# A change to a kernel

A Trainium2 kernel in Tile for eight cores. Each change is traced through the code before it is run; then its result is given, and at the end why.

## The inputs

From the reference program:

~~~python
kernel_name = 'mk_adj_ffn_d2_adj_r2_6b20e5'
~~~

The reference program's inputs, by name, type and shape, before any split over the cores:

~~~text
x: bfloat16 [16, 512, 256]
adj: bfloat16 [16, 512, 512]
L0_gnn_W1: bfloat16 [256, 256]
L0_gnn_b1: bfloat16 [256]
L0_gnn_W2: bfloat16 [256, 256]
L0_gnn_b2: bfloat16 [256]
L0_gnn_W3: bfloat16 [256, 256]
L0_gnn_b3: bfloat16 [256]
L0_ffn_Wr: bfloat16 [8, 256]
L0_ffn_br: bfloat16 [8]
L0_ffn_W1: bfloat16 [8, 256, 512]
L0_ffn_b1: bfloat16 [8, 512]
L0_ffn_W2: bfloat16 [8, 512, 256]
L0_ffn_b2: bfloat16 [8, 256]
L1_gnn_Wp: bfloat16 [8, 256, 32]
L1_gnn_bp: bfloat16 [8, 32]
L1_gnn_C: bfloat16 [8, 32, 32]
L1_ffn_gate_w: bfloat16 [64, 256]
L1_ffn_w1: bfloat16 [64, 256, 128]
L1_ffn_w3: bfloat16 [64, 256, 128]
L1_ffn_w2: bfloat16 [64, 128, 256]
L1_ffn_sw1: bfloat16 [256, 256]
L1_ffn_sw3: bfloat16 [256, 256]
L1_ffn_sw2: bfloat16 [256, 256]
~~~

## The kernel

This version passes the check below. Parts that the changes do not touch are left out, as marked.

~~~python
from collections import defaultdict
from contextlib import ExitStack
from itertools import chain
import concourse.bass as bass
import concourse.tile as tile
from concourse import mybir
from concourse.replica_groups import get_cc_xor_peer_info
from concourse.kernels.custom_comms.mesh import tile_mesh_allgather_device
F32 = mybir.dt.float32
BF16 = mybir.dt.bfloat16
I32 = mybir.dt.int32
ALU = mybir.AluOpType
ACT = mybir.ActivationFunctionType
AX = mybir.AxisListType
GROUPS = [list(range(8))]
MAGIC = 12582912.0
NBLK = 80
NSLOT = 64 * NBLK
UNITS = (4, 2)
DUMP = 100000.0
ROW = 258
LAG = 6.0
def input_shard_spec():
    return {}
def kernel(tc, ins, outs):
    nc = tc.nc
    pid = nc.partition_id()
    es = ExitStack()
    with es:
        W = es.enter_context(tc.tile_pool(name="W", bufs=1))
        sb = es.enter_context(tc.tile_pool(name="sb", bufs=2))
        ps = es.enter_context(tc.tile_pool(name="ps", bufs=3, space=bass.MemoryType.PSUM))
        pS = es.enter_context(tc.tile_pool(name="pS", bufs=2, space=bass.MemoryType.PSUM))
        dr = es.enter_context(tc.tile_pool(name="dr", bufs=1, space=bass.MemoryType.DRAM))
        def psf(shape, name):
            return ps.tile(shape, F32, name=name, tag="g")
        def psb(shape, name):
            return ps.tile(shape, BF16, name=name, tag="g")
        xin, adjr = [], []
        for g in range(2):
            xi = W.tile([128, 4, 256], BF16, name=f"xin{g}")
            xin.append(xi)
        for g in range(2):
            ar = sb.tile([128, 8, 2, 256], BF16, name="every", bufs=2)
            adjr.append(ar[:, 0:4].rearrange("p a b c -> p a (b c)"))
        def load_x(g):
            nc.sync.dma_start(
                out=xin[g][:],
                in_=ins["x"][bass.ds(pid + 8 * g, 1), :, :].rearrange("o (t p) d -> p (o t) d", p=128),
            )
        def load_adj(g):
            nc.sync.dma_start(
                out=adjr[g],
                in_=ins["adj"][bass.ds(pid + 8 * g, 1), :, :].rearrange("o (t p) d -> p (o t) d", p=128),
            )
        load_x(0)
        load_adj(0)
        gW1 = W.tile([128, 2, 256], BF16, name="gW1")
        gW2 = W.tile([128, 2, 256], BF16, name="gW2")
        gW3 = W.tile([128, 2, 256], BF16, name="gW3")
        rows = W.tile([1, 520], BF16, name="rows")
        brow = W.tile([38, 128], BF16, name="brow")
        b2e = W.tile([8, 256], BF16, name="b2e")
        rin = W.tile([72, 256], BF16, name="rin")
        Wp = W.tile([128, 2, 256], BF16, name="Wp")
        Craw = W.tile([128, 2, 32], BF16, name="Craw")
        s13 = W.tile([128, 2, 2, 256], BF16, name="s13")
        s2 = W.tile([128, 2, 256], BF16, name="s2")
        nc.scalar.dma_start(out=gW1[:], in_=ins["L0_gnn_W1"][:, :].rearrange("(p k) h -> p k h", k=2))
        nc.scalar.dma_start(out=brow[0:2, :], in_=ins["L0_gnn_b1"][:].rearrange("(a b) -> a b", b=128))
        nc.scalar.dma_start(out=brow[2:4, :], in_=ins["L0_gnn_b2"][:].rearrange("(a b) -> a b", b=128))
        nc.scalar.dma_start(out=brow[4:36, :], in_=ins["L0_ffn_b1"][:, :].rearrange("e (a b) -> (e a) b", b=128))
        nc.scalar.dma_start(out=brow[36:38, :], in_=ins["L1_gnn_bp"][:, :].rearrange("(a h) j -> a (h j)", a=2))
        nc.sync.dma_start(out=gW2[:], in_=ins["L0_gnn_W2"][:, :].rearrange("(k p) h -> p k h", k=2))
        nc.sync.dma_start(out=gW3[:], in_=ins["L0_gnn_W3"][:, :].rearrange("(k p) h -> p k h", k=2))
        nc.sync.dma_start(out=rows[:, 0:256], in_=ins["L0_gnn_b3"][:].unsqueeze(0))
        nc.sync.dma_start(out=rin[64:72, :], in_=ins["L0_ffn_Wr"][:, :])
        nc.sync.dma_start(out=rin[0:64, :], in_=ins["L1_ffn_gate_w"][:, :])
        nc.sync.dma_start(out=Craw[:], in_=ins["L1_gnn_C"][:, :, :].rearrange("(a h) j k -> (h j) a k", a=2))
        load_x(1)
        load_adj(1)
        nc.sync.dma_start(out=rows[:, 512:520], in_=ins["L0_ffn_br"][:].unsqueeze(0))
        nc.sync.dma_start(out=b2e[:], in_=ins["L0_ffn_b2"][:, :])
        nc.sync.dma_start(out=rows[:, 256:512], in_=ins["L1_gnn_bp"][:, :].rearrange("h j -> (h j)").unsqueeze(0))
        for k in range(2):
            nc.sync.dma_start(
                out=Wp[:, k, :].rearrange("p (h j) -> p h j", h=8),
                in_=ins["L1_gnn_Wp"][:, :, :].rearrange("h (p k) j -> k p h j", k=2)[k],
            )
        nc.sync.dma_start(out=s13[:, 0], in_=ins["L1_ffn_sw1"][:, :].rearrange("(p k) h -> p k h", k=2))
        nc.sync.dma_start(out=s13[:, 1], in_=ins["L1_ffn_sw3"][:, :].rearrange("(p k) h -> p k h", k=2))
        nc.sync.dma_start(out=s2[:], in_=ins["L1_ffn_sw2"][:, :].rearrange("(k p) d -> p k d", p=128))
        wcat = dr.tile([64, 3, 128, 256], BF16, name="wcat")
        pieces = [(4 * q, w) for q in range(16) for w in range(3)]
        def copy_weights(n):
            for _ in range(n):
                q, w = pieces.pop(0)
                src = ins["L1_ffn_" + ("w1", "w3", "w2")[w]][q : q + 4].rearrange("e a b -> e (a b)")
                last_c[:] = [nc.sync.dma_start(out=wcat[q : q + 4, w].rearrange("e p f -> e (p f)"), in_=src)]
        last_c = []
        copy_weights(13)
        identf = W.tile([128, 128], F32, name="identf")
        nc.gpsimd.memset(identf[:], 0.0)
        nc.gpsimd.affine_select(
            out=identf[:], in_=identf[:], compare_op=ALU.not_equal, fill=1.0, base=0,
            pattern=[[-1, 128]], channel_multiplier=1,
        )
        ident = W.tile([128, 128], BF16, name="ident")
        nc.vector.tensor_copy(out=ident[:], in_=identf[:])
        ones = W.tile([128, 128], BF16, name="ones")
        nc.vector.memset(ones[:], 1.0)
        onesf = W.tile([128, 128], F32, name="onesf")
        nc.gpsimd.memset(onesf[:], 1.0)
        tri = W.tile([128, 128], BF16, name="tri")
        nc.gpsimd.affine_select(
            out=tri[:], in_=onesf[:], compare_op=ALU.is_gt, fill=0.0, base=0,
            pattern=[[1, 128]], channel_multiplier=-1,
        )
        hmask = W.tile([128, 4, 32], BF16, name="hmask")
        nc.gpsimd.affine_select(
            out=hmask[:], in_=onesf[:].rearrange("p (a b) -> p a b", a=4), compare_op=ALU.is_ge, fill=0.0, base=0,
            pattern=[[-32, 4], [0, 32]], channel_multiplier=1,
        )
        nc.gpsimd.affine_select(
            out=hmask[:], in_=hmask[:], compare_op=ALU.is_ge, fill=0.0, base=31,
            pattern=[[32, 4], [0, 32]], channel_multiplier=-1,
        )
        iotp = W.tile([NBLK, 1], F32, name="iotp")
        nc.gpsimd.iota(iotp[:], pattern=[[0, 1]], base=0, channel_multiplier=1,
                       allow_small_or_imprecise_dtypes=True)
        rtri = W.tile([128, 8, 8], F32, name="rtri")
        nc.gpsimd.affine_select(
            out=rtri[:], in_=onesf[:, 0:64].rearrange("p (a b) -> p a b", a=8), compare_op=ALU.is_gt, fill=0.0,
            base=0, pattern=[[1, 8], [-1, 8]], channel_multiplier=0,
        )
        before = W.tile([128, 8], F32, name="before")
        nc.gpsimd.dma_start(out=before[:], in_=rtri[:, bass.ds(pid, 1), :].rearrange("p o r -> p (o r)"))
        iot8 = W.tile([128, 8], F32, name="iot8")
        nc.gpsimd.iota(iot8[:], pattern=[[1, 8]], base=0, channel_multiplier=0, allow_small_or_imprecise_dtypes=True)
        iotd = W.tile([128, 8], F32, name="iotd")
        nc.gpsimd.iota(iotd[:], pattern=[[128, 8]], base=0, channel_multiplier=1,
                       allow_small_or_imprecise_dtypes=True)
        nhalf = W.tile([128, 8], F32, name="nhalf")
        nc.gpsimd.memset(nhalf[:], -0.5)
        ebase = W.tile([128, 8], F32, name="ebase")
        nc.gpsimd.memset(ebase[:], 2.718281828459045)
        zero = W.tile([128, 2 * ROW], BF16, name="zero")
        nc.vector.memset(zero[:], 0.0)
        scratch = [dr.tile([512 * UNITS[g] + 1024, ROW], BF16, name=f"scr{g}") for g in range(2)]
        scrf = dr.tile([NSLOT + 1024, ROW], BF16, name="scrf")
        iott = W.tile([128, 512], BF16, name="iott")
        iotc = W.tile([128, 4], F32, name="iotc")
        def zero_fill(eng, buf, n):
            for i in range(0, n, 2560):
                m = min(2560, n - i)
                eng.dma_start(
                    out=buf[i : i + m, :].rearrange("(a p b) d -> p a (b d)", p=128, b=2),
                    in_=zero[:].unsqueeze(1).broadcast_to([128, m // 256, 2 * ROW]),
                )
        pb = psb([128, 38], "pb")
        nc.tensor.transpose(pb[:], brow[:], ident[0:38, 0:38])
        bcol = W.tile([128, 38], F32, name="bcol")
        nc.vector.tensor_copy(out=bcol[:], in_=pb[:])
        b1col = W.tile([128, 8, 4], F32, name="b1col")
        nc.vector.tensor_copy(out=b1col[:], in_=pb[:, 4:36].rearrange("p (e k) -> p e k", e=8))
        pr = psb([128, 2, 72], "pr")
        for k in range(2):
            nc.tensor.transpose(pr[:, k, :], rin[:, k::2], ident[0:72, 0:72])
        rT = W.tile([128, 2, 72], BF16, name="rT")
        nc.vector.tensor_copy(out=rT[:], in_=pr[:])
        Cbd0 = W.tile([128, 2, 4, 32], BF16, name="Cbd0")
        for a in range(2):
            nc.vector.tensor_tensor(
                out=Cbd0[:, a], in0=hmask[:], in1=Craw[:, a, :].unsqueeze(1).broadcast_to([128, 4, 32]), op=ALU.mult
            )
        pc = psb([128, 2, 128], "pc")
        for a in range(2):
            nc.tensor.transpose(pc[:, a, :], Cbd0[:, a].rearrange("p a b -> p (a b)"), ident[:])
        Cbd = W.tile([128, 2, 128], BF16, name="Cbd")
        nc.vector.tensor_copy(out=Cbd[:], in_=pc[:])
        everyc = [W.tile([128, 8, 64], F32, name=f"everyc{g}") for g in range(2)]
        last_pow = []
        left = W.tile([128, 64], F32, name="left")
        def layernorm(x, g, pool=False):
            st = sb.tile([128, 4, 6], F32, name="lnst", tag="lnst")
            mv = sb.tile([128, 4, 2], F32, name="lnmv", tag="lnmv")
            for t in range(4):
                nc.vector.bn_stats(out=st[:, t], in_=x[:, t])
                nc.vector.bn_aggr(out=mv[:, t], in_=st[:, t])
            ve = sb.tile([128, 4], F32, name="lnve", tag="lnve")
            nc.vector.tensor_scalar(out=ve[:], in0=mv[:, :, 1], scalar1=1e-5, scalar2=None, op0=ALU.add)
            rs = sb.tile([128, 4], F32, name="lnrs", tag="lnrs")
            if pool:
                last_pow.append(nc.gpsimd.tensor_tensor(out=rs[:], in0=ve[:], in1=nhalf[:, 0:4], op=ALU.pow))
            else:
                nc.vector.tensor_scalar(
                    out=rs[:].bitcast(I32), in0=ve[:].bitcast(I32), scalar1=-0.5, scalar2=1597463007.0,
                    op0=ALU.mult, op1=ALU.add,
                )
                nc.vector.tensor_scalar(out=ve[:], in0=ve[:], scalar1=-0.5, scalar2=None, op0=ALU.mult)
                for _ in range(2):
                    sq = sb.tile([128, 4], F32, name="lnsq")
                    nc.vector.tensor_tensor(out=sq[:], in0=rs[:], in1=rs[:], op=ALU.mult)
                    nc.vector.tensor_tensor(out=sq[:], in0=sq[:], in1=ve[:], op=ALU.mult)
                    nc.vector.scalar_tensor_tensor(
                        out=rs[:], in0=sq[:], scalar=1.5, in1=rs[:], op0=ALU.add, op1=ALU.mult
                    )
            xn = sb.tile([128, 4, ROW], BF16, name="xn", tag=f"xn{g}", bufs=1)
            for t in range(4):
                nc.vector.tensor_scalar(
                    out=xn[:, t, 0:256], in0=x[:, t], scalar1=mv[:, t, 0:1], scalar2=rs[:, t : t + 1],
                    op0=ALU.subtract, op1=ALU.mult,
                )
            return xn
        def transp(xn, g, bufs=1, act=False):
            xT = sb.tile([128, 2, 512], BF16, name="xT", tag=f"xT{g}", bufs=bufs)
            pt = psb([128, 2, 512], "pt")
            for t in range(4):
                for k in range(2):
                    nc.tensor.transpose(pt[:, k, 128 * t : 128 * t + 128], xn[:, t, k:256:2], ident[:])
            if act:
                nc.scalar.copy(out=xT[:], in_=pt[:])
            else:
                nc.vector.tensor_copy(out=xT[:], in_=pt[:])
            return xT
        def graph(g):
            xT = transp(layernorm(xin[g], g, True), g)
            yield
            adjT = sb.tile([128, 4, 512], BF16, name="adjT", tag=f"adjT{g}", bufs=1)
# ... lines 230 to 239 left out
            x1 = sb.tile([128, 4, 256], F32, name="x1", tag=f"x1{g}", bufs=1)
            for li, (w, bi) in enumerate(((gW1, 0), (gW2, 2), (gW3, None))):
                sup = sb.tile([128, 4, 256], BF16, name="sup", tag=f"sup{g}", bufs=1)
# ... lines 243 to 252 left out
                if li < 2:
                    xT = sb.tile([128, 2, 512], BF16, name="xT", tag=f"xT{g}", bufs=1)
# ... lines 255 to 282 left out
            if g == 0:
                with tc.issue_after(last_pow[-1].ins):
# ... lines 285 to 289 left out
                    for q in range(2):
                        zero_fill(nc.gpsimd, scratch[q], 512 * UNITS[q])
            xT = transp(xn, g)
            yield
# ... lines 294 to 300 left out
            lg = sb.tile([128, 4, 8], F32, name="lg", tag=f"lg{g}", bufs=1)
            nc.vector.tensor_copy(out=lg[:], in_=pl[:])
            yield
            mx = sb.tile([128, 4, 8], F32, name="mx", tag=f"mx{g}", bufs=1)
            for t in range(4):
                nc.vector.max(out=mx[:, t], in_=lg[:, t])
            comb = sb.tile([128, 4, 8], F32, name="comb", tag=f"comb{g}", bufs=1)
            sel = sb.tile([128, 4, 8], BF16, name="sel")
# ... lines 309 to 316 left out
            act = sb.tile([128, 8], F32, name="act")
            nc.vector.tensor_reduce(out=act[:], in_=pn[:].rearrange("p t e -> p e t"), axis=AX.X, op=ALU.add)
            nc.vector.tensor_scalar(out=act[:], in0=act[:], scalar1=0.0, scalar2=None, op0=ALU.is_gt)
            cum = sb.tile([128, 8], F32, name="cum")
# ... lines 321 to 323 left out
            nact = sb.tile([1, 1], I32, name="nact", tag=f"nact{g}", bufs=1)
            nc.vector.tensor_copy(out=nact[:], in_=cum[0:1, 7:8])
            nc.vector.tensor_tensor(out=cum[:], in0=cum[:], in1=act[:], op=ALU.subtract)
            sel8 = sb.tile([128, 8, 8], F32, name="sel8", tag=f"sel8{g}", bufs=1)
# ... lines 328 to 334 left out
            eid = sb.tile([1, 8, 8], F32, name="eid")
# ... lines 336 to 338 left out
            eidf = sb.tile([1, 8], F32, name="eidf")
            nc.vector.tensor_reduce(out=eidf[:], in_=eid[:], axis=AX.X, op=ALU.add)
            eidi = sb.tile([1, 8], I32, name="eidi", tag=f"eidi{g}", bufs=1)
            nc.vector.tensor_copy(out=eidi[:], in_=eidf[:])
            yield
            df = sb.tile([128, 4, 8], F32, name="df")
# ... lines 345 to 347 left out
            th = sb.tile([128, 4, 8], F32, name="th")
            nc.scalar.activation(out=th[:], in_=df[:], func=ACT.Tanh, scale=0.5)
            dn = sb.tile([128, 4, 8], F32, name="dn")
            nc.vector.tensor_scalar(out=dn[:], in0=th[:], scalar1=1.0, scalar2=None, op0=ALU.add)
            nc.vector.reciprocal(out=dn[:], in_=dn[:])
            ex = sb.tile([128, 4, 8], F32, name="ex")
            nc.vector.tensor_scalar(out=ex[:], in0=dn[:], scalar1=2.0, scalar2=-1.0, op0=ALU.mult, op1=ALU.add)
            sm = sb.tile([128, 4], F32, name="sm")
# ... lines 356 to 362 left out
            combj = sb.tile([128, 8, 4], F32, name="combj", tag=f"combj{g}", bufs=1)
            prod = sb.tile([128, 8, 4, 8], F32, name="prod", bufs=1)
# ... lines 365 to 375 left out
            combT = sb.tile([8, 512], BF16, name="combT", tag=f"combT{g}", bufs=1)
# ... lines 377 to 388 left out
            def experts(js):
# ... lines 390 to 392 left out
                for j, er in zip(js, ers):
                    rare = js[0] > 0
                    ew = sb.tile([128, 2, 1024], BF16, name="ew", tag="ewr" if rare else "ew", bufs=1 if rare else 4)
                    eb = sb.tile([128, 4], F32, name="eb", tag="ebr" if rare else "eb", bufs=1 if rare else 4)
# ... lines 397 to 411 left out
                for j in js:
                    ew, eb = wl[j]
                    hT = [
                        sb.tile([128, 512], BF16, name="hT", tag="hTr" if rare else "hT", bufs=4 if rare else 6)
# ... lines 416 to 456 left out
            XpT = sb.tile([128, 2, 512], BF16, name="XpT", bufs=1)
            XcT = sb.tile([128, 2, 512], BF16, name="XcT", bufs=1)
            XpR = sb.tile([128, 4, 256], BF16, name="XpR", bufs=1)
# ... lines 460 to 486 left out
            for a in range(2):
                pav = ps.tile([128, 2, 256], F32, name="pav", bufs=1)
# ... lines 489 to 492 left out
                for mt in range(4):
                    for hp in range(2):
                        pS_ = pS.tile([128, 2, 512], F32, name="pS")
# ... lines 496 to 502 left out
                        sm_ = sb.tile([128, 2, 512], BF16, name="sm_")
# ... lines 504 to 507 left out
                        at = sb.tile([128, 2, 512], BF16, name="at")
# ... lines 509 to 518 left out
                nc.vector.scalar_tensor_tensor(
                    out=x3[:, :, 128 * a : 128 * a + 128], in0=pav, scalar=0.0,
                    in1=x2[:, :, 128 * a : 128 * a + 128], op0=ALU.max, op1=ALU.add,
                )
            yield 'gnn'
# ... lines 524 to 532 left out
            lg = sb.tile([128, 4, 64], F32, name="lg2", bufs=1)
            nc.vector.tensor_copy(out=lg[:], in_=pl[:])
            yield
            mx = sb.tile([128, 4, 8], F32, name="mx2", tag=f"mx2{g}", bufs=1)
            for t in range(4):
                nc.vector.max(out=mx[:, t], in_=lg[:, t])
            ev = sb.tile([128, 4, 2], F32, name="ev", tag=f"ev{g}", bufs=1)
            nc.vector.tensor_scalar(out=ev[:], in0=mx[:, :, 0:2], scalar1=-1.0, scalar2=None, op0=ALU.mult)
# ... lines 541 to 544 left out
            oh = sb.tile([128, 2, 4, 64], BF16, name="oh", tag=f"oh{g}", bufs=1)
# ... lines 546 to 549 left out
            ohs = sb.tile([128, 4, 64], BF16, name="ohs", tag=f"ohs{g}", bufs=1)
# ... lines 551 to 559 left out
            pos = sb.tile([128, 5, 64], F32, name="pos", tag=f"pos{g}", bufs=1)
# ... lines 561 to 567 left out
            with tc.issue_after(pc.ins):
                nc.vector.tensor_scalar(out=ev[:], in0=ev[:], scalar1=1.0, scalar2=None, op0=ALU.add)
                nc.vector.reciprocal(out=ev[:], in_=ev[:])
                ssum = sb.tile([128, 4], F32, name="ssum", tag=f"ssum{g}", bufs=1)
# ... lines 572 to 574 left out
                xe = [xn, sb.tile([128, 4, ROW], BF16, name="xe", tag=f"xe{g}", bufs=1)]
# ... lines 576 to 581 left out
            def shared():
                for a in range(2):
                    p1 = psf([128, 512], "p1" + "ab"[g])
                    p3 = psf([128, 512], "p3" + "ab"[g])
                    for w, pp in ((0, p1), (1, p3)):
                        for k in range(2):
                            nc.tensor.matmul(
                                pp[:], s13[:, w, k, 128 * a : 128 * a + 128], xT[:, k], start=(k == 0), stop=(k == 1)
                            )
                    swiglu(p1[:], p3[:], hs[:, a])
                    yield
            hs = sb.tile([128, 2, 512], BF16, name="hs", tag=f"hs{g}", bufs=1)
            res["hs", g] = shared()
            yield "m1"
            gsum = sb.tile([128, 8, 64], F32, name="gsum", bufs=1)
# ... lines 597 to 600 left out
            goff = sb.tile([128, 64], F32, name="goff", bufs=1)
            nc.vector.tensor_reduce(out=goff[:], in_=gsum[:].rearrange("p r e -> p e r"), axis=AX.X, op=ALU.add)
            nval = sb.tile([128, 64], F32, name="nval", tag=f"nval{g}", bufs=1)
# ... lines 604 to 609 left out
            nc.vector.scalar_tensor_tensor(
                out=nval[:], in0=nval[:], scalar=0.0, in1=tot, op0=ALU.max, op1=ALU.min
            )
            nbk = sb.tile([128, 64], F32, name="nbk", tag=f"nbk{g}", bufs=1)
# ... lines 614 to 617 left out
            bend = sb.tile([128, 64], F32, name="bend", tag=f"bend{g}", bufs=1)
# ... lines 619 to 621 left out
            cmp = sb.tile([NBLK, 64], F32, name="cmp", bufs=1)
            nc.vector.tensor_scalar(out=cmp[:], in0=bend[0:NBLK, :], scalar1=iotp[:], scalar2=None, op0=ALU.is_le)
            ebk = sb.tile([NBLK, 1], F32, name="ebk")
# ... lines 625 to 629 left out
            ebi = sb.tile([1, NBLK], I32, name="ebi", tag=f"ebi{g}", bufs=1)
            nc.vector.tensor_scalar(out=ebi[:], in0=pe[:], scalar1=63.0, scalar2=None, op0=ALU.min)
            yield
            base = sb.tile([128, 64], F32, name="base")
            nc.vector.tensor_tensor(out=base[:], in0=bend[:], in1=nbk[:], op=ALU.subtract)
            nc.vector.tensor_scalar(out=base[:], in0=base[:], scalar1=64.0, scalar2=None, op0=ALU.mult)
            sl = sb.tile([128, 4, 64], F32, name="sl", bufs=1)
# ... lines 637 to 645 left out
            slk = sb.tile([128, 8], F32, name="slk", tag=f"slk{g}", bufs=1)
            tmp = sb.tile([128, 2, 4, 64], F32, name="tmp", bufs=1)
# ... lines 648 to 654 left out
            def scatter(buf, lim):
                far = sb.tile([128, 8], F32, name="far")
                nc.vector.tensor_scalar(out=far[:], in0=iotd[:], scalar1=float(lim), scalar2=None, op0=ALU.add)
                inn = sb.tile([128, 8], F32, name="inn")
                nc.vector.tensor_scalar(out=inn[:], in0=slk[:], scalar1=float(lim), scalar2=None, op0=ALU.is_lt)
                dst = sb.tile([128, 8], F32, name="dst")
                nc.vector.tensor_tensor(out=dst[:], in0=slk[:], in1=far[:], op=ALU.subtract)
                nc.vector.tensor_tensor(out=dst[:], in0=dst[:], in1=inn[:], op=ALU.mult)
                sli = sb.tile([128, 8], I32, name="sli", tag=f"sli{g}", bufs=1)
                anchor["sli"] = nc.vector.tensor_tensor(out=sli[:], in0=dst[:], in1=far[:], op=ALU.add)
                prev_sc = []
                for k in range(2):
                    for t in range(4):
# ... lines 668 to 675 left out
                        prev_sc.append(sc.ins)
            lim = 512 * UNITS[g]
            scatter(scratch[g], lim)
            if g == 0:
# ... lines 680 to 686 left out
            def load_w(u):
                wov = sb.tile([128, 8, 768], BF16, name="wov", bufs=3)
# ... lines 689 to 701 left out
            def load_x(u, src):
                xs = sb.tile([128, 4, ROW], BF16, name="xs", bufs=3)
                nc.sync.dma_start(
                    out=xs[:], in_=src[512 * u : 512 * u + 512, :].rearrange("(b p) d -> p b d", p=128)
                )
                return xs
            def hidden(wov, sT):
                p13 = pS.tile([128, 2, 512], F32, name="pS")
# ... lines 710 to 718 left out
                hr = sb.tile([128, 512], BF16, name="hr")
                marks["hr"].append(swiglu(p13[:, 0], p13[:, 1], hr[:]))
                return hr
            def rows_of(u, wov, xs, hr):
                meta = sb.tile([128, 4, 2], F32, name="meta")
# ... lines 724 to 726 left out
                sel = sb.tile([128, 4, 512], BF16, name="selw", tag="ew", bufs=4)
# ... lines 728 to 732 left out
                yr = sb.tile([128, 4, 256], BF16, name="yr", bufs=2)
# ... lines 734 to 745 left out
            def add_start(last):
                acc = [
                    ps.tile([128, 2, 256], F32, name="pav", bufs=1),
# ... lines 749 to 757 left out
                        for a in range(2):
                            nc.tensor.matmul(
                                acc[h][:, n], hs[:, a, 128 * t : 128 * t + 128], s2[:, a], start=False, stop=False
                            )
                return acc
            def add_rows(acc, sel, yr, h, last):
                for b in range(4):
                    for n in range(2):
                        t = 2 * h + n
                        nc.tensor.matmul(
                            acc[h][:, n], sel[:, b, 128 * t : 128 * t + 128], yr[:, b],
                            start=False, stop=(last and b == 3 and n == 1),
                        )
            def load(m, n, src):
                both = [(load_w(u), load_x(u, src)) for u in range(min(m, n))]
                return [w for w, _ in both], [x for _, x in both]
            def units(n, src, ahead, out):
                ws, xs = ahead
                m = len(ws)
                hr = [None] * n
                part = x3
                def done(v):
                    r = rows_of(v, ws[v], xs[v], hr[v])
                    if v + m < n:
                        ws.append(load_w(v + m))
                        xs.append(load_x(v + m, src))
                    return r
                for u in range(n + 1):
                    if u < n:
                        sT = transp(xs[u], "s", 2, g == 0 and u > 1)
                        yield
                        hr[u] = hidden(ws[u], sT)
                        yield
                    if u % 2 == 1:
                        acc = add_start(u == n - 1)
                        first = done(u - 1)
                        yield
                    elif u > 0:
                        second = done(u - 1)
                        if u == n:
                            to = out
                        elif u == 2:
                            to = sb.tile([128, 4, 256], F32, name="part", bufs=1)
                        else:
                            to = part
                        for h in range(2):
                            add_rows(acc, *first, h, False)
                        for h in range(2):
                            add_rows(acc, *second, h, True)
                            r = slice(2 * h, 2 * h + 2)
                            nc.vector.tensor_tensor(out=to[:, r], in0=acc[h][:], in1=part[:, r], op=ALU.add)
                        part = to
                        yield
            ahead = load(3, UNITS[g], scratch[g])
            yield "ml"
            ot = sb.tile([128, 4, 256], BF16, name="ot", bufs=2)
            rout = units(UNITS[g], scratch[g], ahead, ot)
            res["rout", g] = rout
            if g == 0:
                for _ in range(2):
                    next(rout)
                    yield
                yield "u0"
            yield "m3"
            yield from rout
            yield "m4"
            def combine(ot, direct=False):
                es = []
                for h in range(2):
                    if g == 1:
                        every = sb.tile([128, 8, 768], BF16, name="wov", bufs=3)
                        every = every[:].rearrange("p a b -> p (a b)")[:, 0:4096]
                        every = every.rearrange("p (r t d) -> p r t d", r=8, t=2)
                    else:
                        every = sb.tile([128, 8, 2, 256], BF16, name="every", bufs=2)[:]
                    es.append((g, h, every))
                flat = [every.rearrange("p r t d -> p r (t d)") for _, _, every in es]
                if direct:
                    with tc.collective(replica_groups=GROUPS, shared_outs=flat, sems=2, stream=f"direct{g}") as cc:
                        for arm in tc.SwitchCoreId([mybir.EngineType.Pool], n=128):
                            rank = arm.logical % 8
                            to = [
                                get_cc_xor_peer_info(arm.logical - rank + r, r, node_id_4=arm.node_id_4)
                                for r in range(8)
                            ]
                            for h in range(2):
                                cc.remote_dma(
                                    flat[h][:, rank], ot[:, 2 * h : 2 * h + 2].rearrange("p t d -> p (t d)"),
                                    remote_sem=cc.sems[h], pid=to[rank].peer_pid,
                                    routing_id=to[rank].peer_routing_id, dma_engine_mask=to[rank].peer_dma_mask,
                                )
                            if rank == 0:
                                n = sum(bin(p.peer_dma_mask).count("1") for p in to)
                                for h in range(2):
                                    cc.wait_inc(cc.sems[h], n, acquire=[flat[h]])
                    return es
                with tc.collective(replica_groups=GROUPS, shared_outs=flat, sems=2, stream="rows") as cc:
                    incs = [
                        cc.remote_dma_broadcast_einops(
                            flat[h], ot[:, 2 * h : 2 * h + 2].rearrange("p t d -> p (t d)"),
                            remote_sem=cc.sems[h], repeat="R p f -> S p R f",
                        )
                        for h in range(2)
                    ]
                    for h in range(2):
                        cc.wait_inc(cc.sems[h], incs[h], acquire=[flat[h]])
                return es
            def rest():
                zero_fill(nc.sync, scrf, NSLOT)
                scatter(scrf, NSLOT)
                of = sb.tile([128, 4, 256], BF16, name="ot", bufs=2)
                for _ in units(NBLK // 8, scrf, load(2, NBLK // 8, scrf), of):
                    pass
                for e in combine(of):
                    store(*e)
            res[g] = (combine(ot, True), rest)
            yield "m5"
        def store(g, h, every, pin=False):
            for t in range(2):
                last_w[:] = [nc.sync.dma_start(
                    out=outs[0][8 * g : 8 * g + 8, 256 * h + 128 * t : 256 * h + 128 * t + 128, :].rearrange(
                        "r p d -> p r d"
                    ),
                    in_=every[:, :, t],
                )]
                if pin:
                    tc.keep_in_program_order(last_w[-1])
        def swiglu(p1, p3, out):
            th = sb.tile([128, 512], F32, name="swt")
            nc.scalar.activation(out=th[:], in_=p1, func=ACT.Tanh, scale=0.5)
            nc.vector.scalar_tensor_tensor(
                out=th[:], in0=th[:], scalar=1.0, in1=p1, op0=ALU.add, op1=ALU.mult
            )
            return nc.vector.tensor_tensor(out=out, in0=th[:], in1=p3, op=ALU.mult)
        last_w = []
        marks = defaultdict(list)
        anchor = {}
        def behind(mark, ins):
            if marks[mark]:
                tc.add_manual_dep(
                    ins.ins, marks[mark][-1].ins.name,
                    mybir.DependencyInfo(mybir.DependencyClass.NoSync, mybir.DependencyReason.DATA),
                    reason="after the units so far",
                )
        res = {}
        gens = [graph(0), graph(1)]
        def drive(q, upto):
            for lab in gens[q]:
                if lab == upto:
                    return
                yield
        def merge(a, b, ca, cb, lag=0.0):
            now, live = [0.0, lag], [a, b]
            while live:
                k = min(range(len(live)), key=lambda v: now[v])
                if next(live[k], "end") == "end":
                    del live[k], now[k]
                else:
                    now[k] += (ca if live[k] is a else cb)
        def alone(a):
            for _ in a:
                pass
        merge(chain(drive(0, "gcn"), drive(0, "fr"), drive(0, "ffn")), chain(drive(1, "gcn"), drive(1, "fr")), 1.1, 1.3, LAG)
        merge(drive(0, "gnn"), drive(1, "ffn"), 1.2, 1.0)
        merge(chain(drive(0, "m1"), drive(0, "m2"), drive(0, "ml")), drive(1, "gnn"), 0.5, 1.0)
        merge(drive(0, "u0"), drive(1, "m1"), 1.0, 1.0, 1.5)
        rout_a = res["rout", 0]
        with tc.issue_after(anchor["pos"].ins):
            for _ in range(2):
                next(rout_a)
            next(rout_a)
        alone(drive(1, "m2"))
        with tc.issue_after(anchor["sli"].ins), tc.issue_after(anchor["pm"].ins):
            alone(drive(0, "m3"))
            merge(drive(0, "m4"), chain(res["hs", 0], res["hs", 1]), 1.0, 1.0)
        marks["hrA"] = marks["hr"][-1:]
        alone(drive(1, "ml"))
        alone(drive(1, "m3"))
        alone(drive(1, "m4"))
        run = sb.tile([1, 16, 64], F32, name="run", tag="ew", bufs=4)
        nc.gpsimd.tensor_copy(out=run[:, 0], in_=everyc[0][0:1, 0])
        for r in range(1, 16):
            nc.gpsimd.tensor_tensor(
                out=run[:, r], in0=run[:, r - 1], in1=everyc[r // 8][0:1, r % 8], op=ALU.add
            )
        nb2 = sb.tile([1, 16, 64], F32, name="nb2", tag="ew", bufs=4)
        rm = nc.vector.tensor_scalar(out=run[:], in0=run[:], scalar1=512.0, scalar2=None, op0=ALU.min)
        behind("hr", rm)
        nc.vector.tensor_tensor(out=nb2[:, 1:16], in0=run[:, 1:16], in1=run[:, 0:15], op=ALU.subtract)
        nc.vector.tensor_copy(out=nb2[:, 0], in_=run[:, 0])
        nc.vector.tensor_scalar(
            out=nb2[:], in0=nb2[:], scalar1=1.0 / 64, scalar2=31.5 / 64, op0=ALU.mult, op1=ALU.add
        )
        nc.vector.tensor_scalar(out=nb2[:], in0=nb2[:], scalar1=MAGIC, scalar2=-MAGIC, op0=ALU.add, op1=ALU.add)
        nbs = sb.tile([1, 2, 8], F32, name="nbs", bufs=1)
        nc.vector.tensor_reduce(
            out=nbs[:].rearrange("p g r -> p (g r)"), in_=nb2[:], axis=AX.X, op=ALU.add
        )
        for g in range(2):
            nc.vector.tensor_scalar(
                out=nbs[:, g], in0=nbs[:, g], scalar1=float(-8 * UNITS[g]), scalar2=0.0, op0=ALU.add, op1=ALU.max
            )
        nbm = sb.tile([1, 1], F32, name="nbm", bufs=1)
        nc.vector.tensor_reduce(out=nbm[:], in_=nbs[:].rearrange("p g r -> p (g r)"), axis=AX.X, op=ALU.max)
        nbi = sb.tile([1, 1], I32, name="nbi", bufs=1)
        nc.vector.tensor_copy(out=nbi[:], in_=nbm[:])
        alone(drive(0, "m5"))
        alone(drive(1, "m5"))
        ea, rest_a = res[0]
        eb, rest_b = res[1]
        with tc.If(nc.sync.partition_id() == 0):
            for e in (*ea, *eb):
                store(*e, pin=True)
        nbr = nc.values_load(nbi[0:1, 0:1], min_val=0, max_val=79)
        with tc.If(nbr > 0):
            with tc.manual_schedule():
                rest_a()
                rest_b()
~~~

## The check

Each version is built for the chip and then run in the instruction-level simulator with its race detector on. The run must end, and the outputs must be finite and agree with the reference within bounds. A version can fail by a data race, a semaphore race, a deadlock, NaN or inf, wrong values, a read of memory that it has not written, or a refusal by the build. The simulator fills memory that was never written with NaN and refuses most reads of bytes that still belong to an earlier tile. Tile gives a tile its slot at its first write; tiles of one tag take their slots in the order in which the code first writes them, while other ready work may be reordered; a deadlock over slots is found when the kernel is built.

## Change 1, to the kernel above

~~~diff
--- before.py
+++ after.py
@@ -16,7 +16,7 @@
 MAGIC = 12582912.0
 NBLK = 80
 NSLOT = 64 * NBLK
-UNITS = (4, 2)
+UNITS = (2, 2)
 DUMP = 100000.0
 ROW = 258
 LAG = 6.0
~~~

### Trace

1. The diff has one hunk: `UNITS = (4, 2)` becomes `UNITS = (2, 2)`. It touches graph 0 only:
   - the rows of `scratch[0]`, the length of its zero fill and `lim`;
   - the prefetch count of `load(3, UNITS[g], ...)` (tags `wov`, `xs`);
   - the trip count `n` of `units`, with its `add_start(u == n - 1)`, `part` and `to = out`;
   - the threshold `float(-8 * UNITS[g])`.

2. Sizes. `scratch[0]` was 512*4+1024 = 3072 rows and is now 2048. `zero_fill(nc.gpsimd, scratch[q], 512 * UNITS[q])` runs with n = 1024: one trip, m = 1024, m // 256 = 4, and 1024 rows split as a=4, p=128, b=2. In `scatter`, `far` is lim + 0..1023, so the largest row is 2047, inside 2048. `load_x` reads rows 0..511 and 512..1023, all zero-filled or scattered. Graph 1 already has exactly these sizes. No access falls out of bounds.

3. Is the overflow test still consistent? The constants 2 * 512 rows = 16 blocks of 64 and `-8 * 2` = -16 match, so a larger block count yields `nbi` > 0 and takes the `rest` path. Whether the drawn input then needs that path cannot be formed here, but the threshold follows the constant.

4. Prefetch. `load(3, 2, ...)` makes min(3, 2) = 2 pairs, against `bufs=3`. In `done(v)`, `v + m < n` is v + 2 < 2, never true, so `ws` and `xs` stay at two entries, and the indices 0 and 1 exist. No list error arises.

5. `units` by hand for n = 2.
   - u=0: `transp`, yield 1; `hidden`, yield 2.
   - u=1: `transp`, yield 3; `hidden`, yield 4; then u % 2 == 1, so `add_start(u == n - 1)`, `done(0)`, yield 5.
   - u=2: no transposition; `done(1)`, `to = out`, the sums, yield 6.

   With n = 4, u=1 called `add_start(False)` and u=3 called `add_start(True)`. The flag at u=1 is now True.

6. Where does yield 5 fall in the driver? Two `next(rout)` calls belong to `drive(0, "u0")`. Then, under `issue_after(anchor["pos"].ins)`, `for _ in range(2): next(rout_a)` gives yields 3 and 4, and the further `next(rout_a)` gives yield 5. So `add_start(True)` for graph 0 is traced there, before `alone(drive(1, "m2"))`.

7. Does `add_start(True)` need something not yet made? Its printed matmul reads `hs[:, a, 128 * t : 128 * t + 128]` against `s2[:, a]`. The guard line is left out. The passing order settles it, though: with n = 4 the same third call traced `add_start(False)` before any write of `hs`, so an unguarded read would have met an unwritten tile there. The only argument is `last`, so the read of `hs` goes with `last` being True.

8. Who writes `hs` of graph 0? Only `swiglu(p1[:], p3[:], hs[:, a])` inside `shared()`, a generator stored by `res["hs", g] = shared()` and not started there. It is advanced only in `merge(drive(0, "m4"), chain(res["hs", 0], res["hs", 1]), 1.0, 1.0)`. That merge comes after the three `next(rout_a)` calls of step 6. A tag `hs0` with `bufs=1` has no earlier writer in the printed lines.

9. The earlier order, for comparison. With n = 4 the merge alternates at equal cost. The m4 side passes u=2 `transp`, `hidden`, the sum, u=3 `transp`, `hidden`, and only on its sixth step `add_start(True)`; the `chain` side finishes graph 0's two halves in its first two steps. So the writes preceded the reads. With n = 2 the read comes first in program order. Tile derives dependencies from the order of accesses: it would order the later write behind the read, not the read behind the write. `issue_after` does not help, since it names `pos` only.

10. Consequence: the 2 * 2 * 2 matmuls of `add_start` take as stationary operand a tile that has no earlier write and, as slots come at the first write, no slot of its own yet. Either the read is refused, or it returns NaN or another tile's bytes.

11. Remaining places. Graph 1's `add_start(True)` is traced in `drive(1, "m4")`, after the merge that finishes `res["hs", 1]`; it closes. The `u == 2` branch making `part` is skipped because `u == n` is tested first; `out` is `ot`, bf16, as graph 1 has it. The `pav` accumulators are opened at u=1 and read at u=2 as before.

12. One fault stands, certain on every schedule: graph 0's `hs` is read before any write. It should show as a read of unwritten memory. NaN in the output, or a build refusal over the slotless tile, are less likely forms of the same fault.

Verdict before the run: it reads memory that it has not written, or goes out of bounds (chance of passing: 4 in 100).

### Result

The version read memory that it had not written, or went out of bounds.

~~~text
concourse.bass_interp.WorkerFailure: Worker process crashed during simulation: 1 (exit code 1), 2 (exit code 1), 3 (exit code 1), 4 (exit code 1), 5 (exit code 1), 6 (exit code 1), 7 (exit code 1), 8 (exit code 1)
Worker 1 raised RuntimeError: Attempt to read data for sbuf tensor hs_2184 (id: 291) accessed memory that's uninitialized
(The other workers' errors are in this exception's `raised`, and on stderr.)
~~~

## Trying a fix

Steps 6 to 10 found it: `hs_2184` is graph 0's `hs`, read in `add_start(True)` at the third `next(rout_a)`, before `shared()` writes it. The repair traces `res["hs", 0]` before that call; graph 1's order already holds and `UNITS = (2, 2)` stays.

~~~diff
--- before.py
+++ after.py
@@ -926,9 +926,10 @@
             for _ in range(2):
                 next(rout_a)
+            alone(res["hs", 0])
             next(rout_a)
         alone(drive(1, "m2"))
         with tc.issue_after(anchor["sli"].ins), tc.issue_after(anchor["pm"].ins):
             alone(drive(0, "m3"))
-            merge(drive(0, "m4"), chain(res["hs", 0], res["hs", 1]), 1.0, 1.0)
+            merge(drive(0, "m4"), res["hs", 1], 1.0, 1.0)
         marks["hrA"] = marks["hr"][-1:]
         alone(drive(1, "ml"))
~~~

Both halves of graph 0's `hs` are now written before its reads, so Tile orders the matmuls behind them. `p1` and `p3` take two of three `g` slots before the accumulators open, and are consumed at once. The remaining risk is the smaller threshold of 16 blocks: the input may now enter `rest_a` and `rest_b`, whose branch may hide a second fault. The ordering itself looks sound. Chance of passing: 77 in 100.

The patched version passed the check.

The pass confirms that tracing graph 0's shared half before the third `next(rout_a)` cures the read. The order is needed, since `add_start(True)` reads `hs` there, but `res["hs", 0]` no longer alternates with `drive(0, "m4")`. The edit to the `merge` line only drops a generator already exhausted, and no run tested either edit alone. Whether the inputs entered `rest_a` and `rest_b` is not shown, and the patched version was not run on a chip.

## Why change 1 failed

The deciding rule is that Tile's dependencies follow traced accesses: a write traced later is ordered behind the read. Before the change only a count protected these lines: the fifth yield of `rout` carried `add_start(False)`, and `add_start(True)` came on the sixth step of the m4 side, after the chain's first two steps.

A chip (not run) would multiply leftover SBUF bytes into graph 0's shared-expert sum.

The trace in hindsight. Steps 6 to 8 decided it, and they hold, as does step 9's count of the passing order.

Step 7 rests partly on left-out lines of `add_start`: that the `hs` read is guarded by `last` was inferred from the passing order. The failing run supports it. It also settles step 10's open choice: the build went through, and the simulator refused the read as uninitialized. The patched version passed, so the check met no second fault behind this one. Step 3 left open whether the inputs need the `rest` path, and neither run shows that.

To carry over. When a trip count changes in a generator that a driver advances by a fixed number of `next` calls, recount which call now carries the last-trip branch, and check that every tile read there has its writer traced earlier.
